# First-chunk attention core: separate PSUM banks for the two batches' dot products, and the squares shared between ScalarE and VectorE

A Trainium2 kernel in raw Bass, reviewed for correctness before it was run.

## The reference

~~~python
import numpy as np
import jax
import jax.numpy as jnp
def _softmax(x, axis=-1):
    return jax.nn.softmax(x, axis=axis)
def _gelu(x):
    return jax.nn.gelu(x, approximate=True)
def _silu(x):
    return jax.nn.silu(x)
def _sigmoid(x):
    return jax.nn.sigmoid(x)
def _layernorm(x, axis=-1, eps=1e-05):
    m = jnp.mean(x, axis=axis, keepdims=True)
    v = jnp.var(x, axis=axis, keepdims=True)
    return (x - m) / jnp.sqrt(v + eps)
def _scatter_add(tgt, idx, src, axis=0):
    return tgt.at[idx].add(src)
def _segment_sum(src, seg, n):
    return jax.ops.segment_sum(src, seg, n)
kernel_name = 'mk_lm_tower_d1_tok_ids512_r4_c87c1f'
def setup_inputs(seed: int=0):
    np.random.seed(seed)
    _w = jnp.asarray
    def _rec_inputs():
        import jax
        import jax.numpy as jnp
        _rk = jax.random.key(seed)
        x = jax.random.randint(jax.random.fold_in(_rk, 1), (2, 2048), 0, 50257, jnp.int32)
        return x
    x = _rec_inputs()
    def _L0_tok_setup():
        import jax, jax.numpy as jnp
        import numpy as np
        D_MODEL = 128
        VOCAB = 50257
        BATCH = 8
        SEQ = 512
        def _positional_encoding(seq_len, d_model, dtype):
            pos = jnp.arange(1, seq_len + 1, dtype=jnp.float32)[:, None]
            i = jnp.arange(d_model)
            exponent = jnp.where(i % 2 == 0, i, i + 1).astype(jnp.float32) / d_model
            angle = pos / 10000.0 ** exponent
            pe = jnp.where(i % 2 == 0, jnp.cos(angle), jnp.sin(angle))
            return pe.astype(dtype)
        key = jax.random.key(seed)
        k1, k2, k3 = jax.random.split(key, 3)
        x = jax.random.randint(k1, (BATCH, SEQ), 0, VOCAB)
        W = jax.random.normal(k2, (D_MODEL, VOCAB), dtype=jnp.float32) * 0.02
        b = jax.random.normal(k3, (D_MODEL,), dtype=jnp.float32) * 0.02
        return {'x': x, 'W': W, 'b': b}
    _L0_tok_all = _L0_tok_setup()
    _L0_tok_in = {k: v for k, v in _L0_tok_all.items() if k in ('W', 'b')}
    del _L0_tok_all
    def _L0_attn_setup():
        import jax, jax.numpy as jnp
        import numpy as np
        EPS = 1e-08
        def _cum_mean(t):
            n = t.shape[-1]
            denom = jnp.arange(1, n + 1, dtype=t.dtype)
            return jnp.cumsum(t, axis=-1) / denom
        key = jax.random.key(seed)
        ks = jax.random.split(key, 4)
        b, n, dim, h = (2, 512, 128, 8)
        x = jax.random.normal(ks[0], (b, n, dim), dtype=jnp.float32)
        w_qkv = jax.random.normal(ks[1], (dim, 3 * dim), dtype=jnp.float32) * dim ** (-0.5)
        w_out = jax.random.normal(ks[2], (dim, dim), dtype=jnp.float32) * dim ** (-0.5)
        b_out = jnp.zeros((dim,), dtype=jnp.float32)
        norm_g = jnp.ones((1, h, 1, 1), dtype=jnp.float32)
        norm_b = jnp.zeros((1, h, 1, 1), dtype=jnp.float32)
        return {'x': x, 'w_qkv': w_qkv, 'w_out': w_out, 'b_out': b_out, 'norm_g': norm_g, 'norm_b': norm_b}
    _L0_attn_all = _L0_attn_setup()
    _L0_attn_in = {k: v for k, v in _L0_attn_all.items() if k in ('w_qkv', 'w_out', 'b_out', 'norm_g', 'norm_b')}
    del _L0_attn_all
    def _L0_ffn_setup():
        import jax, jax.numpy as jnp
        import numpy as np
        B, N, DIM = (1, 512, 128)
        DH, H = (64, 8)
        E, FF = (8, 512)
        def _layernorm(x, g, b, eps=1e-05):
            mu = jnp.mean(x, axis=-1, keepdims=True)
            var = jnp.mean(jnp.square(x - mu), axis=-1, keepdims=True)
            return (x - mu) * jax.lax.rsqrt(var + eps) * g + b
        def _l2norm(x, eps=1e-12):
            return x / jnp.sqrt(jnp.sum(jnp.square(x), axis=-1, keepdims=True) + eps)
        key = jax.random.key(seed)
        ks = jax.random.split(key, 12)
        g = lambda k, shape: jax.random.normal(k, shape, jnp.float32) * 0.02
        return {'x': jax.random.normal(ks[0], (B, N, DIM), jnp.float32), 'ln_g': jnp.ones((DIM,), jnp.float32), 'ln_b': jnp.zeros((DIM,), jnp.float32), 'Wq': g(ks[1], (DIM, DIM)), 'Wk': g(ks[2], (DIM, DIM)), 'Wv': g(ks[3], (DIM, DIM)), 'Wo': g(ks[4], (DIM, DIM)), 'qn_g': jnp.ones((DH,), jnp.float32), 'kn_g': jnp.ones((DH,), jnp.float32), 'gate_W': g(ks[5], (DIM, E)), 'gate_b': jnp.zeros((E,), jnp.float32), 'W1': g(ks[6], (E, DIM, FF)), 'b1': jnp.zeros((E, FF), jnp.float32), 'W2': g(ks[7], (E, FF, DIM)), 'b2': jnp.zeros((E, DIM), jnp.float32)}
    _L0_ffn_all = _L0_ffn_setup()
    _L0_ffn_in = {k: v for k, v in _L0_ffn_all.items() if k in ('ln_g', 'ln_b', 'Wq', 'Wk', 'Wv', 'Wo', 'qn_g', 'kn_g', 'gate_W', 'gate_b', 'W1', 'b1', 'W2', 'b2')}
    del _L0_ffn_all
    return {'x': x, 'L0_tok_W': _L0_tok_in['W'], 'L0_tok_b': _L0_tok_in['b'], 'L0_attn_w_qkv': _L0_attn_in['w_qkv'], 'L0_attn_w_out': _L0_attn_in['w_out'], 'L0_attn_b_out': _L0_attn_in['b_out'], 'L0_attn_norm_g': _L0_attn_in['norm_g'], 'L0_attn_norm_b': _L0_attn_in['norm_b'], 'L0_ffn_ln_g': _L0_ffn_in['ln_g'], 'L0_ffn_ln_b': _L0_ffn_in['ln_b'], 'L0_ffn_Wq': _L0_ffn_in['Wq'], 'L0_ffn_Wk': _L0_ffn_in['Wk'], 'L0_ffn_Wv': _L0_ffn_in['Wv'], 'L0_ffn_Wo': _L0_ffn_in['Wo'], 'L0_ffn_qn_g': _L0_ffn_in['qn_g'], 'L0_ffn_kn_g': _L0_ffn_in['kn_g'], 'L0_ffn_gate_W': _L0_ffn_in['gate_W'], 'L0_ffn_gate_b': _L0_ffn_in['gate_b'], 'L0_ffn_W1': _L0_ffn_in['W1'], 'L0_ffn_b1': _L0_ffn_in['b1'], 'L0_ffn_W2': _L0_ffn_in['W2'], 'L0_ffn_b2': _L0_ffn_in['b2']}
def reference(x, L0_tok_W, L0_tok_b, L0_attn_w_qkv, L0_attn_w_out, L0_attn_b_out, L0_attn_norm_g, L0_attn_norm_b, L0_ffn_ln_g, L0_ffn_ln_b, L0_ffn_Wq, L0_ffn_Wk, L0_ffn_Wv, L0_ffn_Wo, L0_ffn_qn_g, L0_ffn_kn_g, L0_ffn_gate_W, L0_ffn_gate_b, L0_ffn_W1, L0_ffn_b1, L0_ffn_W2, L0_ffn_b2):
    import jax
    import jax.numpy as jnp
    def _L0_tok_ref(x, W, b):
        import jax, jax.numpy as jnp
        import numpy as np
        D_MODEL = 128
        VOCAB = 50257
        BATCH = 8
        SEQ = 512
        def _positional_encoding(seq_len, d_model, dtype):
            pos = jnp.arange(1, seq_len + 1, dtype=jnp.float32)[:, None]
            i = jnp.arange(d_model)
            exponent = jnp.where(i % 2 == 0, i, i + 1).astype(jnp.float32) / d_model
            angle = pos / 10000.0 ** exponent
            pe = jnp.where(i % 2 == 0, jnp.cos(angle), jnp.sin(angle))
            return pe.astype(dtype)
        emb = jnp.take(W.T, x, axis=0) + b
        pe = _positional_encoding(x.shape[1], W.shape[0], emb.dtype)
        return emb + pe[None, :, :]
    def _L0_attn_ref(x, w_qkv, w_out, b_out, norm_g, norm_b):
        import jax, jax.numpy as jnp
        import numpy as np
        EPS = 1e-08
        def _cum_mean(t):
            n = t.shape[-1]
            denom = jnp.arange(1, n + 1, dtype=t.dtype)
            return jnp.cumsum(t, axis=-1) / denom
        b, n, dim = x.shape
        h = norm_g.shape[1]
        d = dim // h
        scale = dim ** (-0.5)
        qkv = (x @ w_qkv).reshape(b, n, 3, h, d).transpose(2, 0, 3, 1, 4)
        q, k, v = (qkv[0], qkv[1], qkv[2])
        dots = jnp.einsum('bhid,bhjd->bhij', q, k) * scale
        causal_mask = jnp.triu(jnp.ones((n, n), dtype=bool), k=1)
        dots = jnp.where(causal_mask, 0.0, dots)
        mu = jnp.diagonal(_cum_mean(dots), axis1=-2, axis2=-1)[..., None]
        t = dots - mu
        s = jnp.diagonal(_cum_mean(t * t), axis1=-2, axis2=-1)[..., None]
        normed = t * jax.lax.rsqrt(s + EPS)
        attn = normed * norm_g + norm_b
        attn = jnp.where(causal_mask, 0.0, attn)
        out = jnp.einsum('bhij,bhjd->bhid', attn, v)
        out = out.transpose(0, 2, 1, 3).reshape(b, n, dim)
        return out @ w_out + b_out
    def _L0_ffn_ref(x, ln_g, ln_b, Wq, Wk, Wv, Wo, qn_g, kn_g, gate_W, gate_b, W1, b1, W2, b2):
        import jax, jax.numpy as jnp
        import numpy as np
        B, N, DIM = (1, 512, 128)
        DH, H = (64, 8)
        E, FF = (8, 512)
        def _layernorm(x, g, b, eps=1e-05):
            mu = jnp.mean(x, axis=-1, keepdims=True)
            var = jnp.mean(jnp.square(x - mu), axis=-1, keepdims=True)
            return (x - mu) * jax.lax.rsqrt(var + eps) * g + b
        def _l2norm(x, eps=1e-12):
            return x / jnp.sqrt(jnp.sum(jnp.square(x), axis=-1, keepdims=True) + eps)
        b, n, d = x.shape
        dh = qn_g.shape[0]
        h = d // dh
        hx = _layernorm(x, ln_g, ln_b)
        q = (hx @ Wq).reshape(b, n, h, dh).transpose(0, 2, 1, 3)
        k = (hx @ Wk).reshape(b, n, h, dh).transpose(0, 2, 1, 3)
        v = (hx @ Wv).reshape(b, n, h, dh).transpose(0, 2, 1, 3)
        scale = jnp.sqrt(jnp.float32(dh))
        q = _l2norm(q) * scale * qn_g
        k = _l2norm(k) * scale * kn_g
        scores = jnp.einsum('bhqd,bhkd->bhqk', q, k) * dh ** (-0.5)
        causal = jnp.tril(jnp.ones((n, n), bool))
        scores = jnp.where(causal, scores, jnp.finfo(scores.dtype).min)
        attn = jax.nn.softmax(scores, axis=-1)
        o = jnp.einsum('bhqk,bhkd->bhqd', attn, v)
        y = o.transpose(0, 2, 1, 3).reshape(b, n, d) @ Wo
        gate = jax.nn.softmax(y @ gate_W + gate_b, axis=-1)
        hid = jax.nn.gelu(jnp.einsum('bnd,edf->bnef', y, W1) + b1)
        eo = jnp.einsum('bnef,efd->bned', hid, W2) + b2
        out = jnp.einsum('bned,bne->bnd', eo, gate)
        return out
    h = _L0_tok_ref(x, L0_tok_W, L0_tok_b)
    h = h + _L0_attn_ref(_layernorm(h, axis=-1), L0_attn_w_qkv, L0_attn_w_out, L0_attn_b_out, L0_attn_norm_g, L0_attn_norm_b)
    h = h + _L0_ffn_ref(_layernorm(h, axis=-1), L0_ffn_ln_g, L0_ffn_ln_b, L0_ffn_Wq, L0_ffn_Wk, L0_ffn_Wv, L0_ffn_Wo, L0_ffn_qn_g, L0_ffn_kn_g, L0_ffn_gate_W, L0_ffn_gate_b, L0_ffn_W1, L0_ffn_b1, L0_ffn_W2, L0_ffn_b2)
    return h
_drawn_inputs = setup_inputs
def setup_inputs(seed=0):
    import zlib
    import numpy as np
    out = dict(_drawn_inputs(seed))
    spreads = {'L0_attn_b_out': (0.0, 2.0),
     'L0_attn_norm_g': (1.0, 0.2),
     'L0_attn_norm_b': (0.0, 0.1),
     'L0_ffn_ln_g': (1.0, 0.6),
     'L0_ffn_ln_b': (0.0, 0.8),
     'L0_ffn_qn_g': (1.0, 0.6),
     'L0_ffn_kn_g': (1.0, 0.6),
     'L0_ffn_gate_b': (0.0, 2.0),
     'L0_ffn_b1': (0.0, 2.0),
     'L0_ffn_b2': (0.0, 2.0)}
    factors = {'L0_ffn_Wq': 8.0,
     'L0_ffn_Wk': 8.0,
     'L0_ffn_Wv': 8.0,
     'L0_ffn_Wo': 8.0,
     'L0_ffn_gate_W': 8.0,
     'L0_ffn_W1': 8.0,
     'L0_ffn_W2': 8.0}
    for name, (base, spread) in spreads.items():
        noise = np.random.default_rng([zlib.crc32(name.encode()), seed]).standard_normal(out[name].shape)
        drawn = base * np.exp(spread * noise) if base else spread * noise
        out[name] = jnp.asarray(drawn.astype(out[name].dtype))
    for name, factor in factors.items():
        out[name] = (out[name] * factor).astype(out[name].dtype)
    return out
~~~

## The kernel before

This version passed the check below.

Parts that the change does not touch are left out, as marked.

~~~python
from contextlib import ExitStack
import numpy as np
import concourse.bass as bass
from concourse import mybir
F32 = mybir.dt.float32
F16 = mybir.dt.float16
I32 = mybir.dt.int32
ALU = mybir.AluOpType
ACT = mybir.ActivationFunctionType
AX = mybir.AxisListType.X
P = 128
B, N, D = 2, 2048, 128
NT = N // P
T = B * NT
HA, DA = 8, 16
HS, DS = 2, 64
E, FF = 8, 512
FT = FF // P
NQ = N // 512
CH = 512
LN_EPS = 1e-5
DOT_EPS = 1e-8 * D
L2_EPS = 1e-12
NEG = -60000.0
WS = 64.0
VW = 2 * DS + 1
XW = 2 * DA + 2
C_ID, C_U, C_L, C_LAST, C_ROW, C_HEAD, C_INV, C_POS = 0, 128, 256, 384, 512, 516, 524, 540
C_END = C_POS + NT * D
R_TB, R_BO, R_GB, R_NG, R_NB = 0, 128, 256, 264, 272
R_END = 280
K_LG, K_LB, K_QG, K_KG, K_B1 = 0, 1, 2, 3, 4
K_END = K_B1 + E * FT
def tower(nc, ids, emb_rows, consts, consts16, rows, cols, w_qkv, w_out, w_sm, w_o, w_gate, w12_rows, b2, out):
    with ExitStack() as ctx:
        def sb(name, shape, dt=F32):
            return ctx.enter_context(nc.sbuf_tensor(name, shape, dt))
        def sem(name):
            return ctx.enter_context(nc.semaphore(name))
# ... lines 40 to 120 left out
        mpad = sb("mpad", [P, 4, HS, DS], F16)
        later = [0]
        def late(n, dt=F32):
            piece = room[:, later[0]:later[0] + n]
            later[0] += n
            assert later[0] <= 8448
            return piece.bitcast(F16) if dt == F16 else piece
        p32 = late(QR * CH).rearrange("p (i t) -> p i t", t=CH)
        phi = late(PR * CH // 2, F16).rearrange("p (i t) -> p i t", t=CH)
        plo = late(PR * CH // 2, F16).rearrange("p (i t) -> p i t", t=CH)
        oT, y32 = late(CH), late(CH)
        qm = late(CH, F16).rearrange("p (i t) -> p i t", t=CH)
        rl = sb("rl", [P, HS, 4])
        och = sb("och", [P, 4, D])
        gt = sb("gt", [P, 2, 4, E])
        gl = sb("gl", [P, 3, 4])
        gT = sb("gT", [E, CH])
        sqf = sq[:].rearrange("p b h j -> p (b h j)")
        stage = [sqf[:, 0:512], sqf[:, 512:1024]]
        scaled = [x2_all[:].rearrange("p i b d -> p (i b d)"), hxT_all[:].rearrange("p i b t -> p (i b t)")]
        hid = cst[:, C_POS:C_POS + 4 * CH].rearrange("p (u t) -> p u t", u=4)
        hhi = sqf[:, 0:2 * CH].bitcast(F16).rearrange("p (u t) -> p u t", u=4)
        hlo = sqf[:, 2 * CH:4 * CH].bitcast(F16).rearrange("p (u t) -> p u t", u=4)
        gs = sb("gs", [P, B * NQ, 4, E])
        ps = ctx.enter_context(nc.psum_tensor("ps", [P, 8, 512], F32))
        names = """load_c load_a load_w load_s load_stage load_stage1 whigh_ready wlow_ready setup stats veps
            rstd hb_ready xn_ready xnT_ps xn0_sb xsT_sb x0_link qkT_ps qkT_sb qkv_ps qkv_sb dt_ps
            dt_sb sq_ready state_ps sgc_ready sg_ready x_ps var_ready r_ready gr_ready grmu_ready coef ao_ready aoT_ps
            aoT_sb pr_ps h1_ready attn0 attnT0_ps attnT0_sb front_link core_link direct_link pos_ready stats2
            st2_link agg2 rr_ready x2_ready x2T_ps hxT_sb qkv2_ps sqqk ss_ready rn_ready qkn_ready
            vhi_ready vlo_ready qkd_ps hi_ready lo_ready sm_ps sm_used max_link mneg mrow_ps mrow_sb s_ps
            p_ready plo_pool plo_dve pv_done o_link o_used oT_ps oT_sb y_ps yhi_ready ylo_ready
            lg_ps lg_link lg_ready eg_ready gate_ready gT_ps gT_sb b2_ps h2_ready hid_ps hid_ready hhi_ready
            hlo_even hlo_odd l2_link x_sb v_link ao_link w2_done eo_used stored"""
        S = {name: sem(name) for name in names.split()}
        GATHERED = [sem(f"gathered{c}") for c in range(NT)]
        NPIECE = 2 * E * FF // 512
        SUMS = [xall[i][:, :, D:].rearrange("p b (h w) -> p b h w", w=XW) for i in range(2)]
        V1 = [xall[i][:, :, 0:D] for i in range(2)]
        STAGED = ["load_stage", "load_stage1"]
        QB = [1, 6]
        RING = 4
        HBANK = [0, 1, 2, 3]
        EBANK = [4, 6]
        LAST = B * NQ - 1
        NEXP = B * NQ * E
        ds = bass.ds
        WAT = {c: [n for n in range(NPIECE) if n * 10 // NPIECE + 4 == c] for c in range(NT)}
        block = ctx.enter_context(nc.Block())
        @block.sync
        def _(sp):
            sp.dma_start(idx[:], ids).then_inc(S["load_c"], 16)
            sp.dma_start(row[:], rows).then_inc(S["load_a"], 16)
            sp.dma_start(cst[:, 0:C_POS + 2 * D], consts[:, 0:C_POS + 2 * D]).then_inc(S["load_a"], 16)
            sp.dma_start(wqkv[:].rearrange("p a d -> p (a d)"), w_qkv).then_inc(S["load_w"], 16)
# ... lines 176 to 182 left out
            sp.dma_start(b2s[:], b2).then_inc(S["load_s"], 16)
            sp.wait_ge(S["var_ready"], 1)
            for n in range(2):
                sp.dma_start(stage[n], w12_rows[:, n * 512:(n + 1) * 512]).then_inc(S[STAGED[n]], 16)
# ... lines 187 to 197 left out
        def _(pool):
# ... lines 199 to 205 left out
            gather(0, B)
            g.memset(mhalf[:], -0.5).then_inc(S["setup"], 1)
            g.memset(ln_eps, LN_EPS).then_inc(S["setup"], 1)
            g.memset(l2_eps, L2_EPS).then_inc(S["setup"], 1)
            gather(B, 2 * B)
            pool.wait_ge(S["setup"], 3)
            def front(c, par):
                pool.wait_ge(S["stats"], c + 1)
                g.tensor_tensor(rs[par][:], mv[par][:, :, 1], ln_eps, ALU.add).then_inc(S["veps"], 1)
                pool.wait_ge(S["veps"], c + 1)
                g.tensor_tensor(rs[par][:], rs[par][:], mhalf[:, 0:B], ALU.pow).then_inc(S["rstd"], 1)
            def out_bias(c):
                pool.wait_ge(S["xn_ready"], c + 1)
                g.tensor_tensor(h_all[:, ds(2 * c, 2), :], h_all[:, ds(2 * c, 2), :],
                                row[:, R_BO:R_BO + D].unsqueeze(1).to_broadcast([P, B, D]),
                                ALU.add).then_inc(S["hb_ready"], 1)
            def state_add(c):
                for b in range(B):
                    pool.wait_ge(S["sgc_ready"], 2 * c + b + 1)
                    g.tensor_tensor(sg[:, b], sg[:, b], sgc[:, b], ALU.add).then_inc(S["sg_ready"], 1)
            def coefs(c):
                pool.wait_ge(S["var_ready"], c + 1)
                g.tensor_tensor(sm[:, 4], sm[:, 3], mhalf[:].rearrange("p (b h) -> p b h", b=B),
                                ALU.pow).then_inc(S["r_ready"], 1)
                pool.wait_ge(S["r_ready"], c + 1)
                g.tensor_tensor(sm[:, 5], sm[:, 4], row[:, R_NG:R_NG + HA].unsqueeze(1).to_broadcast([P, B, HA]),
                                ALU.mult).then_inc(S["gr_ready"], 1)
                pool.wait_ge(S["gr_ready"], c + 1)
                g.tensor_tensor(sm[:, 6], sm[:, 5], sm[:, 0], ALU.mult).then_inc(S["grmu_ready"], 1)
                pool.wait_ge(S["grmu_ready"], c + 1)
                g.tensor_tensor(sm[:, 7], row[:, R_NB:R_NB + HA].unsqueeze(1).to_broadcast([P, B, HA]), sm[:, 6],
                                ALU.subtract).then_inc(S["coef"], 1)
            def weights_low(n):
                piece = w12[:, 4 * n:4 * n + 4]
                pool.wait_ge(S["whigh_ready"], n + 1)
                g.tensor_tensor(piece[:, :, 1, :], scaled[n % 2].rearrange("p (w d) -> p w d", d=D),
                                piece[:, :, 0, :], ALU.subtract).then_inc(S["wlow_ready"], 1)
            front(0, 0)
            gather(4, 6)
            for i in range(2):
                g.memset(kv[i][:, :, :, 2 * DA:2 * DA + 1], 1.0).then_inc(S["setup"], 1)
                g.memset(kv[i][:, :, :, 2 * DA + 1:], 0.0).then_inc(S["setup"], 1)
            g.memset(sg[:], 0.0).then_inc(S["setup"], 1)
            front(1, 1)
            g.memset(v16[:, :, :, DS:DS + 1], 1.0).then_inc(S["setup"], 1)
            g.memset(mpad[:], 0.0).then_inc(S["setup"], 1)
            pool.wait_ge(S["setup"], 10)
            pool.wait_ge(S["load_a"], 32)
            out_bias(0)
# ... lines 255 to 279 left out
            def l2_factors(c):
                par = c % 2
                pool.wait_ge(S["ss_ready"], c + 1)
                g.tensor_tensor(ss[:, par, 1], ss[:, par, 0], l2_eps, ALU.add).then_inc(S["l2_link"], 1)
                pool.wait_ge(S["l2_link"], c + 1)
                g.tensor_tensor(ss[:, par, 2], ss[:, par, 1], mhalf[:, 0:8], ALU.pow).then_inc(S["rn_ready"], 1)
# ... lines 286 to 300 left out
            def low_y(m):
                pool.wait_ge(S["yhi_ready"], m + 1)
                g.tensor_tensor(ylo[:, m * CH:(m + 1) * CH], y32, yhi[:, m * CH:(m + 1) * CH],
                                ALU.subtract).then_inc(S["ylo_ready"], 1)
            for s in range(NSTEP + LAG):
                for i in (2 * s, 2 * s + 1):
# ... lines 307 to 318 left out
        def _(act):
            a = nc.scalar
            def shifted(c, par, first=False):
                act.wait_ge(S["xnT_ps"], c + 1)
                a.copy(xnT[par].rearrange("p b t -> p (b t)"), ps[:, 0, 0:B * P]).then_inc(S["xn0_sb"], 1)
                if first:
                    act.wait_ge(S["x0_link"], 2)
                for b in range(B):
                    last = a.activation(xsT[par][:, b], ps[:, 0, b * P:(b + 1) * P], ACT.Identity, bias=x0[:, b:b + 1])
                last.then_inc(S["xsT_sb"], 1)
            def queries_keys(c, par, first=False):
                act.wait_ge(S["qkT_ps"], c + 1)
                if not first:
                    a.copy(kT[par].rearrange("p b t -> p (b t)"), ps[:, 1, B * P:])
                spread = ps[:, 1, B * P:] if first else ps[:, 1, 0:B * P]
                for z in range(4):
                    a.activation(qv[par][:, z].rearrange("p b t -> p (b t)"), spread,
                                 ACT.Copy, scale=cst[:, C_ROW + z:C_ROW + z + 1])
                a.copy(qT[par].rearrange("p b t -> p (b t)"), ps[:, 1, 0:B * P]).then_inc(S["qkT_sb"], 1)
            def rows_out(c, par, b, read=True):
                act.wait_ge(S["qkv_ps"], 2 * c + b + 1)
                if read and b == 0:
                    act.wait_ge(S["var_ready"], c - 1)
                a.copy(qk[par][:, b], ps[:, 2, 0:2 * D])
                a.copy(kv[par][:, b, :, 0:2 * DA].rearrange("p h (a e) -> p a h e", e=DA),
                       ps[:, 2, D:3 * D].rearrange("p (a h e) -> p a h e", a=2, e=DA)).then_inc(S["qkv_sb"], 1)
            def sums_out(c, cur, b, first=False, read=True):
                act.wait_ge(S["x_ps"], 2 * c + b + 1)
                if first:
                    a.copy(V1[cur][:, b], ps[:, 5 + b, 0:D])
                    a.copy(SUMS[cur][:, b, :, DA:2 * DA],
                           ps[:, 5 + b, D:D + HA * XW].rearrange("p (h w) -> p h w", w=XW)[:, :, DA:2 * DA]
                           ).then_inc(S["x_sb"], 1)
                else:
                    if read and b == 0:
                        act.wait_ge(S["ao_ready"], c - 1)
                    a.copy(xall[cur][:, b], ps[:, 5 + b, 0:D + HA * XW]).then_inc(S["x_sb"], 1)
            def ao_out(c):
                act.wait_ge(S["aoT_ps"], c + 1)
                a.copy(aoT.rearrange("p b t -> p (b t)"), ps[:, 0, B * P:]).then_inc(S["aoT_sb"], 1)
            def weights_high(n):
                act.wait_ge(S[STAGED[n % 2]], 16 * (n // 2 + 1))
                a.activation(w12[:, 4 * n:4 * n + 4, 0, :], stage[n % 2].rearrange("p (w d) -> p w d", d=D),
                             ACT.Copy, scale=WS)
                a.activation(scaled[n % 2], stage[n % 2], ACT.Copy, scale=WS).then_inc(S["whigh_ready"], 1)
            a.preload_act_table(ACT.Exp)
            shifted(0, 0, first=True)
            queries_keys(0, 0, first=True)
            for b in range(B):
                rows_out(0, 0, b, read=False)
            shifted(1, 1)
            queries_keys(1, 1)
            for b in range(B):
                rows_out(1, 1, b, read=False)
            for b in range(B):
                act.wait_ge(S["attnT0_ps"], b + 1)
                act.wait_ge(S["sq_ready"], b + 1)
                a.copy(dtm[:, b].rearrange("p (z h) j -> p z (h j)", z=2), ps[:, 3:5, :]).then_inc(S["attnT0_sb"], 1)
            for b in range(B):
                sums_out(0, 0, b, first=True)
            def step_a(c, nxt, more=True, read=True):
                cur = 1 - nxt
                if more:
                    shifted(c + 1, nxt)
                    queries_keys(c + 1, nxt)
                    rows_out(c + 1, nxt, 0)
                sums_out(c, cur, 0, read=read)
                ao_out(c - 1)
                if more:
                    rows_out(c + 1, nxt, 1)
                sums_out(c, cur, 1, read=read)
                for n in WAT[c]:
                    weights_high(n)
            step_a(1, 0, read=False)
            for c in range(2, NT - 2, 2):
                for u in range(2):
                    step_a(c + u, 1 - u)
            step_a(NT - 2, 1)
            def normed_T(c):
                act.wait_ge(S["x2T_ps"], c + 1)
                if c == 0:
                    act.wait_ge(S["wlow_ready"], NPIECE)
                a.activation(hxT[c % 2].rearrange("p b t -> p (b t)"), ps[:, x2_bank(c), 0:B * P],
                             ACT.Identity, bias=col[:, K_LB:K_LB + 1], scale=col[:, K_LG:K_LG + 1]
                             ).then_inc(S["hxT_sb"], 1)
            def squares(c):
                q = QB[c % 2]
                act.wait_ge(S["qkv2_ps"], c + 1)
                if c:
                    act.wait_ge(S["ss_ready"], c)
                a.activation(qk2[:], ps[:, q:q + B, 0:2 * D], ACT.Square).then_inc(S["sqqk"], 1)
                a.copy(v16[:, 2 * c:2 * c + B, :, 0:DS],
                       ps[:, q:q + B, 2 * D:3 * D].rearrange("p b (h d) -> p b h d", h=HS)).then_inc(S["vhi_ready"], 1)
            def high_qk(c):
                act.wait_ge(S["qkd_ps"], c + 1)
                bank = t_bank(c)
                a.activation(chunk(qh, c), ps[:, bank, 0:2 * P].rearrange("p (b t) -> p b t", b=B),
# ... lines 416 to 434 left out
            def max_row(it):
                act.wait_ge(S["mrow_ps"], it + 1)
                a.copy(qm[:, it % 2], ps[:, row_bank(it), :]).then_inc(S["mrow_sb"], 1)
            def out_part(m, j):
                if j == 1:
                    act.wait_ge(S["oT_ps"], m + 1)
                    a.copy(oT, ps[:, 5, :]).then_inc(S["oT_sb"], 1)
                if j == 2:
                    act.wait_ge(S["y_ps"], m + 1)
                    if m:
                        act.wait_ge(S["ylo_ready"], m)
                    a.copy(y32, ps[:, 5, :])
                    a.copy(yhi[:, m * CH:(m + 1) * CH], ps[:, 5, :]).then_inc(S["yhi_ready"], 1)
                if j == 3:
                    act.wait_ge(S["lg_ready"], m + 1)
                    a.activation(gt[:, 1], gt[:, 0], ACT.Exp).then_inc(S["eg_ready"], 1)
                if j == 4:
                    act.wait_ge(S["gT_ps"], m + 1)
                    a.activation(gT[:], ps[0:E, 5, :], ACT.Copy, scale=WS).then_inc(S["gT_sb"], 1)
            squares(NT - 1)
            max_row(0)
            for s in range(NSTEP + LAG + 6):
                if s < NSTEP:
                    lo = STEPS[s][2] * P
                    for i in (2 * s, 2 * s + 1):
                        act.wait_ge(S["s_ps"], s + 1)
                        if i >= QR:
                            act.wait_ge(S[low_sem(i - QR)], low_count(i - QR))
                        if i >= PR:
                            act.wait_ge(S["pv_done"], i - PR + 1)
                        a.activation(p32[:, i % QR, lo:], ps[:, i % 3, lo:], ACT.Exp)
                        a.activation(phi[:, i % PR, lo:], ps[:, i % 3, lo:], ACT.Exp).then_inc(S["p_ready"], 1)
# ... lines 467 to 474 left out
            for n in range(NEXP):
                for f in range(FT):
                    k = n % E * FT + f
                    act.wait_ge(S["hid_ps"], n * FT + f + 1)
                    act.wait_ge(S["hlo_even" if f % 2 == 0 else "hlo_odd"], 2 * n + f // 2 + 1)
                    a.activation(hid[:, f], ps[:, HBANK[f], :], ACT.Gelu_apprx_tanh,
                                 bias=col[:, K_B1 + k:K_B1 + k + 1], scale=1.0 / WS).then_inc(S["hid_ready"], 1)
# ... lines 482 to 484 left out
        def _(dve):
# ... lines 486 to 489 left out
            def token_bias(c0, c1):
                v.tensor_tensor(pos[:, c0:c1], pos[:, c0:c1], row[:, R_TB:R_TB + D].unsqueeze(1).to_broadcast([P, c1 - c0, D]),
                                ALU.add).then_inc(S["pos_ready"], 1)
            dve.wait_ge(S["load_a"], 32)
            token_bias(0, 2)
            dve.wait_ge(S["pos_ready"], 1)
            def embed(c, par):
                h = h_all[:, ds(2 * c, 2), :]
                dve.wait_ge(GATHERED[c], 16 * B)
                v.tensor_tensor(h, h, cst[:, ds(C_POS + c * D, D)].unsqueeze(1).to_broadcast([P, B, D]),
                                ALU.add).then_inc(S["front_link"], 1)
                dve.wait_ge(S["front_link"], 2 * c + 1)
                v.memset(credit[:, 13:14], 0.0)
# ... lines 503 to 517 left out
            def state_out(c, b, first=False):
                dve.wait_ge(S["state_ps"], 2 * c + b + 1)
                if not first:
                    dve.wait_ge(S["sg_ready"], 2 * c + b - 1)
                v.tensor_tensor(sgc[:, b].rearrange("p (h w) -> p h w", w=XW),
                                ps[:, 7, 0:HA * XW].rearrange("p (h w) -> p h w", w=XW),
                                head.unsqueeze(2).to_broadcast([P, HA, XW]), ALU.mult).then_inc(S["sgc_ready"], 1)
            def h1_out(c):
                dve.wait_ge(S["pr_ps"], c + 1)
                dve.wait_ge(S["hb_ready"], c + 1)
                h = h_all[:, ds(2 * c, 2), :]
                v.tensor_tensor(h, ps[:, 0, B * P:].rearrange("p (b d) -> p b d", b=B), h, ALU.add
                                ).then_inc(S["h1_ready"], 1)
            embed(0, 0)
            embed(1, 1)
            normed(0, 0)
            dve.wait_ge(S["xn0_sb"], 1)
            v.tensor_reduce(x0[:], xnT[0], AX, ALU.add
                            ).then_inc(S["x0_link"], 1)
            dve.wait_ge(S["x0_link"], 1)
            v.tensor_scalar(x0[:], x0[:], -1.0 / P, None, ALU.mult).then_inc(S["x0_link"], 1)
            normed(1, 1)
            dve.wait_ge(S["load_w"], 64)
            v.tensor_scalar(qkg8[:], col[:, K_QG:K_QG + 1], float(DS) ** 0.5, None, ALU.mult).then_inc(S["pos_ready"], 1)
            token_bias(2, NT)
            dve.wait_ge(S["pos_ready"], 3)
            links = 0
            def link(ins):
                nonlocal links
                links += 1
                ins.then_inc(S["direct_link"], 1)
                dve.wait_ge(S["direct_link"], links)
            low_h = lower.unsqueeze(1).to_broadcast([P, HA, P])
            inv0 = cst[:, C_INV:C_INV + 1]
            for b in range(B):
                dve.wait_ge(S["dt_ps"], b + 1)
                v.tensor_tensor(dtm[:, b], ps[:, 3:5, :].rearrange("p z (h j) -> p (z h) j", j=P), low_h,
                                ALU.mult).then_inc(S["dt_sb"], 1)
            for b in range(B):
                dve.wait_ge(S["dt_sb"], b + 1)
                link(v.tensor_reduce(sm[:, 1, b], dtm[:, b], AX, ALU.add))
                link(v.tensor_scalar(sm[:, 0, b], sm[:, 1, b], inv0, None, ALU.mult))
                link(v.tensor_tensor(sq[:, b], dtm[:, b], sm[:, 0, b].unsqueeze(2).to_broadcast([P, HA, P]), ALU.subtract))
                v.tensor_tensor(dtm[:, b], sq[:, b], low_h, ALU.mult).then_inc(S["attn0"], 1)
                dve.wait_ge(S["attn0"], b + 1)
                v.tensor_tensor(sq[:, b], dtm[:, b], dtm[:, b], ALU.mult).then_inc(S["sq_ready"], 1)
                dve.wait_ge(S["sq_ready"], b + 1)
                link(v.tensor_reduce(sm[:, 1, b], sq[:, b], AX, ALU.add))
            v.tensor_scalar(sm[:, 3], sm[:, 1], inv0, DOT_EPS, ALU.mult, ALU.add).then_inc(S["var_ready"], 1)
            for b in range(B):
                state_out(0, b, first=True)
            def outputs(c, cur, first=False):
                dve.wait_ge(S["coef"], c + 1)
                dve.wait_ge(S["x_sb"], 2 * c + 2)
                if not first:
                    dve.wait_ge(S["aoT_ps"], c)
                shift = row[:, R_NB:R_NB + HA].unsqueeze(1).to_broadcast([P, B, HA]) if first else sm[:, 7]
                v.tensor_tensor(ao.rearrange("p b (h e) -> p b h e", e=DA), SUMS[cur][:, :, :, DA:2 * DA],
                                sm[:, 5].unsqueeze(3).to_broadcast([P, B, HA, DA]), ALU.mult)
                v.tensor_tensor(ao2.rearrange("p b (h e) -> p b h e", e=DA),
                                V1[cur].rearrange("p b (h e) -> p b h e", e=DA),
                                shift.unsqueeze(3).to_broadcast([P, B, HA, DA]), ALU.mult
                                ).then_inc(S["ao_link"], 1)
                dve.wait_ge(S["ao_link"], c + 1)
                v.tensor_tensor(ao, ao, ao2, ALU.add).then_inc(S["ao_ready"], 1)
            def variances(c, cur):
                k = 4 * (c - 1)
                dve.wait_ge(S["x_sb"], 2 * c + 2)
                v.tensor_tensor(prod.rearrange("p b (h e) -> p b h e", e=DA), SUMS[cur][:, :, :, 0:DA],
                                qk[cur][:, :, 0:D].rearrange("p b (h e) -> p b h e", e=DA), ALU.mult).then_inc(S["core_link"], 1)
                inv = cst[:, ds(C_INV + c, 1)]
                v.tensor_scalar(sm[:, 0].unsqueeze(3), SUMS[cur][:, :, :, 2 * DA:2 * DA + 1], inv, None, ALU.mult
                                ).then_inc(S["core_link"], 1)
                dve.wait_ge(S["core_link"], k + 1)
                v.tensor_reduce(ab[:], prod.rearrange("p b (h e) -> p b h e", e=DA), AX, ALU.add
                                ).then_inc(S["core_link"], 1)
                dve.wait_ge(S["core_link"], k + 2)
                v.tensor_tensor(sm[:, 2], sm[:, 0], sm[:, 0], ALU.mult).then_inc(S["core_link"], 1)
                dve.wait_ge(S["core_link"], k + 4)
                v.scalar_tensor_tensor(sm[:, 1], ab[:], inv, sm[:, 2], ALU.mult, ALU.subtract
                                       ).then_inc(S["v_link"], 1)
                dve.wait_ge(S["v_link"], c)
                v.tensor_scalar(sm[:, 3], sm[:, 1], 0.0, DOT_EPS, ALU.max, ALU.add).then_inc(S["var_ready"], 1)
            def masked(c, b):
                dve.wait_ge(S["dt_ps"], 2 * c + b + 1)
                dve.wait_ge(S["x_ps"], 2 * c + b - 1)
                v.tensor_tensor(dtm[:, b], ps[:, 3:5, :].rearrange("p z (h j) -> p (z h) j", j=P),
                                upper.unsqueeze(1).to_broadcast([P, HA, P]), ALU.mult).then_inc(S["dt_sb"], 1)
            def step_a(c, nxt, more=2, first=False):
                cur = 1 - nxt
# ... lines 608 to 650 left out
            def low_v(c):
                q = QB[c % 2]
                dve.wait_ge(S["vhi_ready"], c + 1)
                v.tensor_tensor(v16[:, 2 * c:2 * c + B, :, DS + 1:],
                                ps[:, q:q + B, 2 * D:3 * D].rearrange("p b (h e) -> p b h e", h=HS),
                                v16[:, 2 * c:2 * c + B, :, 0:DS], ALU.subtract).then_inc(S["vlo_ready"], 1)
            def unit_qk(c):
                q = QB[c % 2]
# ... lines 659 to 661 left out
                v.tensor_tensor(qkn[:].rearrange("p b (g e) -> p b g e", e=DS),
                                ps[:, q:q + B, 0:4 * DS].rearrange("p b (g e) -> p b g e", e=DS),
                                ss[:, c % 2, 2].rearrange("p (b g) -> p b g", b=B).unsqueeze(3)
                                .to_broadcast([P, B, 4, DS]), ALU.mult).then_inc(S["qkn_ready"], 1)
            def low_qk(c):
                bank = t_bank(c)
# ... lines 668 to 765 left out
            def head_out(it):
# ... lines 767 to 772 left out
                v.tensor_tensor(och[:].rearrange("p r (h d) -> p h r d", h=HS), o[:, :, :, 0:DS],
                                rl[:].unsqueeze(3).to_broadcast([P, HS, 4, DS]), ALU.mult).then_inc(S["o_used"], 1)
            for s in range(NSTEP + LAG + 8):
                if s == 0:
# ... lines 777 to 799 left out
            def add_rows(n, r):
# ... lines 801 to 808 left out
                v.scalar_tensor_tensor(hr, ps[:, EBANK[n % 2], r * D:(r + 1) * D], gs[:, m, r, n % E:n % E + 1], hr,
                                       ALU.mult, ALU.add).then_inc(S["eo_used"], 1)
            def halves(n, f):
                s = n * FT + f
# ... lines 813 to 819 left out
                v.tensor_tensor(hlo[:, f], hid[:, f], hhi[:, f], ALU.subtract
                                ).then_inc(S["hlo_even" if f % 2 == 0 else "hlo_odd"], 1)
            for n in range(NEXP):
                for f in range(FT):
# ... lines 824 to 829 left out
        def _(pe):
            t_ = nc.tensor
            def mm(o, l, r, start=True, stop=True):
                return t_.matmul(o, l, r, start=start, stop=stop, skip_group_check=True)
            def xn_T(c, par, first=False):
                pe.wait_ge(S["xn_ready"], c + 1)
                if not first:
                    pe.wait_ge(S["xsT_sb"], c)
                    pe.wait_ge(S["h1_ready"], c - 2)
                for b in range(B):
                    last = t_.transpose(ps[:, 0, b * P:(b + 1) * P], xn[par][:, b], ident)
                last.then_inc(S["xnT_ps"], 1)
            def project(c, par, first=False):
                pe.wait_ge(S["xsT_sb"], c + 1)
                if not first:
                    pe.wait_ge(S["qkT_sb"], c)
                mm(ps[:, 1, 0:B * P], wqkv[:, 0], xnT[par].rearrange("p b t -> p (b t)"))
                mm(ps[:, 1, B * P:], wqkv[:, 1], xsT[par].rearrange("p b t -> p (b t)")).then_inc(S["qkT_ps"], 1)
            def project_rows(c, par, b, first=False):
                if not (first and b == 0):
                    pe.wait_ge(S["qkv_sb"], 2 * c + b)
                mm(ps[:, 2, 0:D], xnT[par][:, b], wqkv[:, 0])
                mm(ps[:, 2, 2 * D:3 * D], xnT[par][:, b], wqkv[:, 2])
                mm(ps[:, 2, D:2 * D], xsT[par][:, b], wqkv[:, 1]).then_inc(S["qkv_ps"], 1)
            def out_T(c):
                pe.wait_ge(S["ao_ready"], c + 1)
                for b in range(B):
                    last = t_.transpose(ps[:, 0, (B + b) * P:(B + b + 1) * P], ao[:, b], ident)
                last.then_inc(S["aoT_ps"], 1)
            def out_project(c):
                pe.wait_ge(S["aoT_sb"], c + 1)
                for b in range(B):
                    last = mm(ps[:, 0, (B + b) * P:(B + b + 1) * P], aoT[:, b], wout[:])
                last.then_inc(S["pr_ps"], 1)
            def dots(par, b, still, moving):
                for z in range(2):
                    half = slice(z * 64, (z + 1) * 64)
                    last = mm(ps[:, 3 + z, :].rearrange("p (v t) -> p v t", v=4), still[par][half, b], moving[par][half, :, b])
                last.then_inc(S["dt_ps"], 1)
            def sums(c, par, b, first=False, state=True):
                pe.wait_ge(S["qkv_sb"], 2 * c + b + 1)
                if not first:
                    pe.wait_ge(S["x_sb"], 2 * c + b - 1)
                mm(ps[:, 5 + b, 0:D].rearrange("p (h e) -> p h e", e=DA), upper, kv[par][:, b, :, DA:2 * DA], stop=first)
                if not first:
                    mm(ps[:, 5 + b, 0:D], last_row, V1[1 - par][:, b], start=False)
                    pe.wait_ge(S["sg_ready"], 2 * c + b - 1)
                    mm(ps[:, 5 + b, D:D + HA * XW], qT[par][:, b], sg[:, b], start=False)
                if not state:
                    return
                if not (first and b == 0):
                    pe.wait_ge(S["sgc_ready"], 2 * c + b)
                mm(ps[:, 7, 0:HA * XW], qk[par][:, b, D:], kv[par][:, b].rearrange("p h w -> p (h w)")
                   ).then_inc(S["state_ps"], 1)
            pe.wait_ge(S["load_a"], 32)
            xn_T(0, 0, first=True)
            pe.wait_ge(S["load_w"], 64)
            project(0, 0, first=True)
            for b in range(B):
                project_rows(0, 0, b, first=True)
            pe.wait_ge(S["qkT_sb"], 1)
            for b in range(B):
                if b:
                    pe.wait_ge(S["dt_sb"], b)
                dots(0, b, qT, qv)
            xn_T(1, 1, first=True)
            pe.wait_ge(S["setup"], 10)
            sums(0, 0, 0, first=True)
            project(1, 1)
            for b in range(B):
                project_rows(1, 1, b)
            pe.wait_ge(S["dt_sb"], B)
            for b in range(B):
                pe.wait_ge(S["attn0"], b + 1)
                if b:
                    pe.wait_ge(S["attnT0_sb"], b)
                for h in range(HA):
                    last = t_.transpose(ps[:, 3 + h // 4, h % 4 * P:(h % 4 + 1) * P], dtm[:, b, h], ident)
                last.then_inc(S["attnT0_ps"], 1)
                if b:
                    sums(0, 0, 1, first=True)
                pe.wait_ge(S["attnT0_sb"], b + 1)
                for h in range(HA):
                    at = D + h * XW + DA
                    last = mm(ps[:, 5 + b, at:at + DA], dtm[:, b, h], kv[0][:, b, h, DA:2 * DA], start=False)
                last.then_inc(S["x_ps"], 1)
            xn_T(2, 0, first=True)
            def step_a(c, nxt, more=True, first=False):
                cur = 1 - nxt
                for b in range(B):
                    pe.wait_ge(S["qkT_sb"], c + 1)
                    pe.wait_ge(S["dt_sb"], 2 * c + b)
                    dots(cur, b, kT, qv)
                    sums(c, cur, b)
                    if more and b == 0 and not first:
                        xn_T(c + 1, nxt)
                if more:
                    project(c + 1, nxt)
                for b in range(B):
                    pe.wait_ge(S["dt_sb"], 2 * c + b + 1)
                    for h in range(HA):
                        at = D + h * XW
                        last = mm(ps[:, 5 + b, at:at + XW], dtm[:, b, h], kv[cur][:, b, h], start=False)
                    last.then_inc(S["x_ps"], 1)
                    if b:
                        if more:
# ... lines 936 to 983 left out
            for b in range(B):
                pe.wait_ge(S["qkT_sb"], c + 1)
                pe.wait_ge(S["dt_sb"], 2 * c + b)
                dots(cur, b, kT, qv)
                sums(c, cur, b, state=False)
# ... lines 989 to 991 left out
            for b in range(B):
                pe.wait_ge(S["dt_sb"], 2 * c + b + 1)
                for h in range(HA):
                    at = D + h * XW
                    last = mm(ps[:, 5 + b, at:at + XW], dtm[:, b, h], kv[cur][:, b, h], start=False)
                last.then_inc(S["x_ps"], 1)
            normed_T(1)
            out_T(NT - 2)
# ... lines 1000 to 1231 left out
BTAIL = NT - 2
PR, QR = 6, 6
LAG = 2
K16 = 8
PE_Y, ACT_Y, DVE_Y = [1, 2, 3, 6, 7], [1, 2, 4, 6], [3, 5, 8]
ITEMS, STEPS, FIRST, MSLOT, RAT, OAT, YAT = plan()
NSTEP = len(STEPS)
NMAX = 8 + sum(len(p) for p in MSLOT.values())
PE_AT, ACT_AT, DVE_AT = [1, 6, 11, 18, 23], [5, 10, 16, 22], [12, 16, 24]
# ... lines 1241 to 1281 left out
def kernel(**inputs):
# ... lines 1283 to 1289 left out
    cols = np.concatenate([a["L0_ffn_ln_g"][:, None], a["L0_ffn_ln_b"][:, None],
                           np.tile(a["L0_ffn_qn_g"], 2)[:, None], np.tile(a["L0_ffn_kn_g"], 2)[:, None],
# ... lines 1292 to 1308 left out
    args = [nc.dram_tensor(k, v.shape, _mybir.dt.from_np(v.dtype), kind="ExternalInput").ap()
            for k, v in arrays.items()]
    args.append(nc.dram_tensor("out", (B * N, D), F32, kind="ExternalOutput").ap())
# ... lines 1312 to 1315 left out
~~~

## The change

The change shortens the serial start of the linear-attention pass, where chunk 0 is handled directly. The second batch's dots go to banks 6 and 7, so TensorE need not wait for VectorE to drain banks 3 and 4, and chunk 1's projections move ahead of the first `sums`. VectorE fuses mean subtraction and causal masking into one `scalar_tensor_tensor` per head. Batch 0's sum of squares moves to ScalarE through `ACT.Square` with `accum_out`, while VectorE keeps batch 1.

~~~diff
--- before.py
+++ after.py
@@ -144,9 +144,9 @@
         gs = sb("gs", [P, B * NQ, 4, E])
         ps = ctx.enter_context(nc.psum_tensor("ps", [P, 8, 512], F32))
         names = """load_c load_a load_w load_s load_stage load_stage1 whigh_ready wlow_ready setup stats veps
             rstd hb_ready xn_ready xnT_ps xn0_sb xsT_sb x0_link qkT_ps qkT_sb qkv_ps qkv_sb dt_ps
-            dt_sb sq_ready state_ps sgc_ready sg_ready x_ps var_ready r_ready gr_ready grmu_ready coef ao_ready aoT_ps
+            dt_sb sq_act sq_dve state_ps sgc_ready sg_ready x_ps var_ready r_ready gr_ready grmu_ready coef ao_ready aoT_ps
             aoT_sb pr_ps h1_ready attn0 attnT0_ps attnT0_sb front_link core_link direct_link pos_ready stats2
             st2_link agg2 rr_ready x2_ready x2T_ps hxT_sb qkv2_ps sqqk ss_ready rn_ready qkn_ready
             vhi_ready vlo_ready qkd_ps hi_ready lo_ready sm_ps sm_used max_link mneg mrow_ps mrow_sb s_ps
             p_ready plo_pool plo_dve pv_done o_link o_used oT_ps oT_sb y_ps yhi_ready ylo_ready
@@ -370,10 +370,16 @@
             queries_keys(1, 1)
             for b in range(B):
                 rows_out(1, 1, b, read=False)
             for b in range(B):
+                if b == 0:
+                    act.wait_ge(S["attn0"], 1)
+                    for h in range(HA):
+                        last = a.activation(sq[:, 0, h], dtm[:, 0, h], ACT.Square, accum_out=sm[:, 1, 0, h:h + 1])
+                    last.then_inc(S["sq_act"], 1)
+                else:
+                    act.wait_ge(S["sq_dve"], 1)
                 act.wait_ge(S["attnT0_ps"], b + 1)
-                act.wait_ge(S["sq_ready"], b + 1)
                 a.copy(dtm[:, b].rearrange("p (z h) j -> p z (h j)", z=2), ps[:, 3:5, :]).then_inc(S["attnT0_sb"], 1)
             for b in range(B):
                 sums_out(0, 0, b, first=True)
             def step_a(c, nxt, more=True, read=True):
@@ -549,21 +555,25 @@
                 dve.wait_ge(S["direct_link"], links)
             low_h = lower.unsqueeze(1).to_broadcast([P, HA, P])
             inv0 = cst[:, C_INV:C_INV + 1]
             for b in range(B):
+                bank = (3, 6)[b]
                 dve.wait_ge(S["dt_ps"], b + 1)
-                v.tensor_tensor(dtm[:, b], ps[:, 3:5, :].rearrange("p z (h j) -> p (z h) j", j=P), low_h,
+                v.tensor_tensor(dtm[:, b], ps[:, bank:bank + 2, :].rearrange("p z (h j) -> p (z h) j", j=P), low_h,
                                 ALU.mult).then_inc(S["dt_sb"], 1)
             for b in range(B):
                 dve.wait_ge(S["dt_sb"], b + 1)
                 link(v.tensor_reduce(sm[:, 1, b], dtm[:, b], AX, ALU.add))
                 link(v.tensor_scalar(sm[:, 0, b], sm[:, 1, b], inv0, None, ALU.mult))
-                link(v.tensor_tensor(sq[:, b], dtm[:, b], sm[:, 0, b].unsqueeze(2).to_broadcast([P, HA, P]), ALU.subtract))
-                v.tensor_tensor(dtm[:, b], sq[:, b], low_h, ALU.mult).then_inc(S["attn0"], 1)
-                dve.wait_ge(S["attn0"], b + 1)
-                v.tensor_tensor(sq[:, b], dtm[:, b], dtm[:, b], ALU.mult).then_inc(S["sq_ready"], 1)
-                dve.wait_ge(S["sq_ready"], b + 1)
-                link(v.tensor_reduce(sm[:, 1, b], sq[:, b], AX, ALU.add))
+                for h in range(HA):
+                    last = v.scalar_tensor_tensor(dtm[:, b, h], dtm[:, b, h], sm[:, 0, b, h:h + 1], lower,
+                                                  ALU.subtract, ALU.mult)
+                last.then_inc(S["attn0"], 1)
+            dve.wait_ge(S["attn0"], 2)
+            v.tensor_tensor(sq[:, 1], dtm[:, 1], dtm[:, 1], ALU.mult).then_inc(S["sq_dve"], 1)
+            dve.wait_ge(S["sq_dve"], 1)
+            link(v.tensor_reduce(sm[:, 1, 1], sq[:, 1], AX, ALU.add))
+            dve.wait_ge(S["sq_act"], 1)
             v.tensor_scalar(sm[:, 3], sm[:, 1], inv0, DOT_EPS, ALU.mult, ALU.add).then_inc(S["var_ready"], 1)
             for b in range(B):
                 state_out(0, b, first=True)
             def outputs(c, cur, first=False):
@@ -860,12 +870,12 @@
                 pe.wait_ge(S["aoT_sb"], c + 1)
                 for b in range(B):
                     last = mm(ps[:, 0, (B + b) * P:(B + b + 1) * P], aoT[:, b], wout[:])
                 last.then_inc(S["pr_ps"], 1)
-            def dots(par, b, still, moving):
+            def dots(par, b, still, moving, bank=3):
                 for z in range(2):
                     half = slice(z * 64, (z + 1) * 64)
-                    last = mm(ps[:, 3 + z, :].rearrange("p (v t) -> p v t", v=4), still[par][half, b], moving[par][half, :, b])
+                    last = mm(ps[:, bank + z, :].rearrange("p (v t) -> p v t", v=4), still[par][half, b], moving[par][half, :, b])
                 last.then_inc(S["dt_ps"], 1)
             def sums(c, par, b, first=False, state=True):
                 pe.wait_ge(S["qkv_sb"], 2 * c + b + 1)
                 if not first:
@@ -888,18 +898,16 @@
             for b in range(B):
                 project_rows(0, 0, b, first=True)
             pe.wait_ge(S["qkT_sb"], 1)
             for b in range(B):
-                if b:
-                    pe.wait_ge(S["dt_sb"], b)
-                dots(0, b, qT, qv)
+                dots(0, b, qT, qv, bank=(3, 6)[b])
             xn_T(1, 1, first=True)
-            pe.wait_ge(S["setup"], 10)
-            sums(0, 0, 0, first=True)
             project(1, 1)
             for b in range(B):
                 project_rows(1, 1, b)
+            pe.wait_ge(S["setup"], 10)
             pe.wait_ge(S["dt_sb"], B)
+            sums(0, 0, 0, first=True)
             for b in range(B):
                 pe.wait_ge(S["attn0"], b + 1)
                 if b:
                     pe.wait_ge(S["attnT0_sb"], b)
~~~

## The check

The check is the build for the chip, then a run in the instruction-level simulator with its race detector on. The run must end, and the outputs must be finite and agree with the reference within bounds. The ways it can end:

A. it passes
B. a data race: two accesses to the same memory (SBUF, PSUM or DRAM) that nothing orders, a PSUM bank conflict among them
C. a semaphore race: a wait that different increments can meet, or an increment or clear that is not ordered with a wait and can change what the wait sees
D. deadlock or hang: instructions wait on each other for ever, whether the build finds the cycle, the simulator stops, or the run times out
E. NaN or inf turns up in an output or on the way
F. wrong values: finite, but they differ from the reference by more than the check allows
G. a read of memory that was never written or still holds another tile's data, or an access out of bounds
H. the build refuses the kernel: no space, an operand or instruction that the hardware rules do not allow, or a check of the builder such as low-precision accumulation
I. the chip stops the program with an error

## The review, before the run

**Banks 6 and 7 (new use).** `dots(0, 1, ..., bank=6)` fills both, and VectorE reads `ps[:, bank:bank + 2, :]` after `dt_ps` 2. Their next writers are `sums(0, 0, 0)` on bank 7 and `sums(0, 0, 1)` on bank 6. Both now stand behind `pe.wait_ge(S["dt_sb"], B)`. Left in its old place, the state matmul would have overwritten live dots in bank 7, but it was moved.

Written bits: the first matmul into bank 6 in `sums` has `start=True`. It clears the bits the dots left, so the `start=False` head matmuls overwrite, as the Trainium skill's PSUM page describes. The state matmul on bank 7 also starts a group. Only columns written afresh are read.

**Banks 3 and 4.** The transposes follow `dt_sb` 2 and `attn0` 1. The second batch's transposes also wait for `attnT0_sb` 1. The two calls of `dots` go to different pairs of banks, and the two halves of each to different banks, so removing the wait between calls creates no shared bank.

**`dtm[:, 0]`.** VectorE's last access is the eight fused operations, and the eighth increments `attn0`. ScalarE waits for 1, reads it for the squares, and waits for `attnT0_ps` 1 before the copy overwrites it. That covers TensorE's reads. ScalarE's own reads precede its write only by program order, with no wait on `sq_act`. This is write-after-read on an in-order engine, not a read of a fresh result, and should be accepted.

**`dtm[:, 1]`.** VectorE's multiply increments `sq_dve`. ScalarE waits for it and for `attnT0_ps` 2 before copying.

**`sm[:, 1]`.** VectorE writes the batch 0 row sums and reads them under `link`, before `attn0` 1. ScalarE's accumulators then replace those eight columns. VectorE's batch 1 work touches only `sm[:, 1, 1]`. The joint `tensor_scalar` waits for `sq_act` 1 and follows the linked batch 1 reduce. One increment after eight activations suffices, because completion is in order; other helpers already rely on that with `last.then_inc`.

**`sq` and the weight stages.** `stage` aliases the first 1024 columns, exactly `sq[:, 0]`, which ScalarE now writes. The stage DMAs wait for `var_ready` 1, which VectorE issues only after `sq_act` 1. `sq[:, 1]` stays with VectorE.

**Deadlock.** ScalarE reaches its squares after chunk 1's `rows_out`. These need `qkv_ps` 3 and 4, which TensorE now issues before waiting for `dt_sb` 2. VectorE waits for `sq_act`, which needs only `attn0` 1. TensorE's `sums(0, 0, 1)` waits for `sgc_ready` 1, from `state_out(0, 0)`. That needs `state_ps` 1, already issued, and `var_ready`. There is no cycle.

**Counts.** `dt_ps` 2, `dt_sb` 2, `attn0` 2, `sq_act` 1, `sq_dve` 1, `state_ps` 2. `link` keeps its own counter, so five uses instead of eight shift nothing shown. One extra semaphore makes about 119 of the 256 on the core, of which some are reserved.

**Moved `setup` wait.** Chunk 1's projections no longer follow `setup` 10. They do not read the memset data. `rows_out` writes `kv` columns below `2 * DA`, and GpSimd's memsets write those from `2 * DA`. Chunk 0 already ran unordered this way. The `kv` reads in `sums` still follow the wait.

**Shapes and numerics.** The operand order matches the existing call in `variances`: `(in0 op0 scalar) op1 in1`, giving `(dtm - mean) * lower`. Operands are `[P, 128]` with a `[P, 1]` scalar, all from partition 0. Accumulation is along the head's 128 keys in fp32, and the masked zeros stay zero. The skill's ScalarE page gives `square` a 1-ulp budget.

**Least trust.** The ScalarE squares: `accum_out` must overwrite the old row sums rather than add to them, and its write must be covered by the instruction's increment. Next comes the unguarded same-engine overwrite of `dtm[:, 0]`. A leftover `sq_ready` in omitted lines would stop the build, though its uses shown are all replaced.

Chances: A 88%, B 4%, C 1%, D 1%, E 1%, F 2%, G 1%, H 2%, I 0%.

Forecast: A.

## The result

The version failed with a data race.

~~~text
RaceCondition: Single-core race (core 0)
WRITE(y2) without proper synchronization with prior op READ(y2) which is Activation instruction #26, but this WRITE is only synchronized with Activation instructions through #23.
Prior Instruction I-1042 : ACT Activation wait:S[attn0]>=1 out=[dt.float32@sq_set:[[2048, 128], [1, 128]], dt.float32@sm_set+16:[[128, 128], [1, 1]]] in=[dt.float32@y2_set+2048:[[4096, 128], [1, 128]], 0, 1, 0] func=ActivationFunctionType.Square 
Current Instruction I-1051 : ACT TensorCopy wait:S[attnT0_ps]>=1 out=[dt.float32@y2_set+2048:[[4096, 128], [1, 1024]]] in=[dt.float32@ps_set+1536:[[4096, 128], [1, 1024]]]  update:S[attnT0_sb]++1
~~~

## The repair

A later version passed the same check. Against the failing version:

~~~diff
--- before.py
+++ after.py
@@ -370,18 +370,19 @@
             queries_keys(1, 1)
             for b in range(B):
                 rows_out(1, 1, b, read=False)
             for b in range(B):
                 if b == 0:
                     act.wait_ge(S["attn0"], 1)
                     for h in range(HA):
                         last = a.activation(sq[:, 0, h], dtm[:, 0, h], ACT.Square, accum_out=sm[:, 1, 0, h:h + 1])
                     last.then_inc(S["sq_act"], 1)
+                    act.wait_ge(S["sq_act"], 1)
                 else:
                     act.wait_ge(S["sq_dve"], 1)
                 act.wait_ge(S["attnT0_ps"], b + 1)
                 a.copy(dtm[:, b].rearrange("p (z h) j -> p z (h j)", z=2), ps[:, 3:5, :]).then_inc(S["attnT0_sb"], 1)
             for b in range(B):
                 sums_out(0, 0, b, first=True)
             def step_a(c, nxt, more=True, read=True):
                 cur = 1 - nxt
                 if more:
~~~

## Why

The fault is a same-engine write after read on `dtm[:, 0]` that no semaphore orders. ScalarE reads the eight heads in `a.activation(sq[:, 0, h], dtm[:, 0, h], ACT.Square, ...)`. It then overwrites all of them with `a.copy(dtm[:, b].rearrange("p (z h) j -> p z (h j)", z=2), ps[:, 3:5, :])`. The last square increments `sq_act`, but for b = 0 the only wait between it and the copy is `act.wait_ge(S["attnT0_ps"], b + 1)`.

The message names this pair. The prior read starts at `y2_set+2048` for 128 elements and writes its accumulator at `sm_set+16`, so it is head 0 of batch 0. The current write starts at the same `y2_set+2048`, covers 1024 elements and reads `ps_set+1536`, which is bank 3 (3 × 512). That is the copy with b = 0.

The numbers 26 and 23 can be counted from the code, numbering from 1 and leaving out the table preload and the waits:

- `shifted(0)` gives 3 instructions and the first `queries_keys` gives 5.
- `rows_out(0, 0, b)` gives 2 for each batch, which brings the count to 12.
- `shifted(1)` gives 3 and `queries_keys(1)` gives 6, which brings it to 21.
- `rows_out(1, 1, 0)` is 22 and 23, and `rows_out(1, 1, 1)` is 24 and 25.
- The squares are 26 to 33.

The copy learns of earlier ScalarE work only through the semaphores ScalarE has waited on, the copy's own and those before it. The earlier ones were all raised before the squares started. `attnT0_ps` comes from TensorE, and the latest ScalarE event TensorE has waited for by then is `qkv_sb` 3, in `project_rows(1, 1, 1)`, where 2·1 + 1 = 3. Instruction 23 makes that increment. The transposes also wait for `attn0`, but that comes from VectorE and is raised before the squares start. So nothing in the chain reaches instructions 26 to 33, and the checker reports the first of them.

The older version did not have this gap. There VectorE read `dtm` for the squares and ScalarE waited on `sq_ready`, an increment by the reader. The change moved the batch 0 reader onto ScalarE and dropped that wait without a replacement. Batch 1 kept one in `act.wait_ge(S["sq_dve"], 1)`.

The repair is a single added line, `act.wait_ge(S["sq_act"], 1)`, placed after the increment and before the copy. The last square supplies the increment, and the version with it passed, so the check accepts one increment as covering all eight reads. This is a real order and not a way to quiet the tool: the copy cannot start until the last square has completed. The wait adds no dependency cycle, because the one semaphore the squares wait on is `attn0` 1, which the transposes before the copy need as well.

The repair changes nothing else. The dots in banks 6 and 7, the fused `scalar_tensor_tensor`, the accumulator output and the moved `setup` wait are the same in both versions, so they were sound under this check.

The message holds one report, so it does not show whether each of the other seven squares would be reported on its own. They have the same missing order by the same lines.

## On a chip

Nothing shown settles whether a chip would go wrong here: the copy would have to overwrite a head before an earlier square on the same in-order engine had read it, and no run or page measures that. The Trainium skill's page "ScalarE: Activation LUTs" says back-to-back activations overlap by about 93 ns, so program order is not a completion fence. Harm looks unlikely from the order of the accesses, since both squares and copy go upward from head 0, but this is inference and not run.

## The review in hindsight

The review found the exact place and then cleared it: "This is write-after-read on an in-order engine, not a read of a fresh result, and should be accepted." It assumed that the race detector treats program order on one engine as enough for a write after a read. No line of the kernel was quoted for that, and the place ended second under "Least trust" with B at 4%.

Two things in the code pointed at the place before any run, though both are waits between engines. The removed line `act.wait_ge(S["sq_ready"], b + 1)` had ordered this copy after the reader of `dtm`. The new branch for b = 1 still does so with `sq_dve`, while b = 0 has no counterpart, although its last square increments `sq_act`. Counting what `attnT0_ps` carries would have confirmed the gap: the latest ScalarE event TensorE had waited for was `qkv_sb` 3, which precedes every square.

The rest of the review's ordering, on the banks, `sm[:, 1]`, the stage alias and the counts, agrees with the repaired version passing.

## What to carry to other kernels

When a change moves a reader from one engine onto the engine that later overwrites the buffer, the old cross-engine wait no longer covers the read, and this check asks for a wait that carries the reader's own completion, or an explicit drain. Here the race detector reported a same-engine write after read on ScalarE, although its queue is in order. For each overwrite, follow the semaphores it waits on back to the last event of its own engine that they cover, and compare that with the position of the last read. A semaphore from another engine says nothing of this engine's work beyond what that engine's waits before the increment carry.
